# A change to a kernel

A Trainium2 kernel in raw Bass. Each change is traced through the code before it is run; then its result is given, and at the end why.

## The inputs

From the reference program:

~~~python
kernel_name = 'mk_flamingo_gated_d1_seqx_r4_1c551d'
~~~

The reference program's inputs, by name, type and shape:

~~~text
x: float32 [32, 128, 256]
ctx_768: float32 [32, 128, 192]
g_xattn: float32 [1]
g_ffn: float32 [1]
L0_xattn_Wq: float32 [256, 1024]
L0_xattn_Wk: float32 [192, 1024]
L0_xattn_Wv: float32 [192, 1024]
L0_xattn_Wo: float32 [1024, 256]
L0_xattn_bo: float32 [256]
L0_ffn_gate_w: float32 [8, 256]
L0_ffn_fc1_w: float32 [8, 1024, 256]
L0_ffn_fc1_b: float32 [8, 1, 1024]
L0_ffn_fc2_w: float32 [8, 1024, 256]
L0_ffn_fc2_b: float32 [8, 1, 256]
~~~

## The kernel

This version passes the check below. Parts that the changes do not touch are left out, as marked.

~~~python
import concourse.bass as bass
from concourse import mybir
from contextlib import ExitStack
P = 128
B, S, D, DE = 32, 128, 256, 192
HEADS, DH = 16, 64
INNER = HEADS * DH
E, H = 8, 1024
N = B * S
CAP = 2 * ((N + E - 1) // E)
EPS = 1e-5
SCALE = 1.0 / 8.0
GB = 4
NG = B // GB
TOK = GB * S
NP = HEADS // 2
DK = D // P
HALF = INNER // 2
R2 = DE - P
HK = H // P
EH = CAP // P
W = D + 2
BIG = 65536.0
V_AHEAD = 2
ROUND_UP = (20480 - 18464) // 4
LINE_UP = 64 // 4
def pass_gate(eng, sem):
    eng.sem_inc(sem, 1)
class Route:
    def __init__(self, sb, tag, nb, u32):
        self.nb = nb
        self.logits, self.top, self.topi = sb(f"logits{tag}", [P, nb, E]), sb(f"top{tag}", [P, nb, E]), sb(f"topi{tag}", [P, nb, E], u32)
        self.choice, self.gdiff = sb(f"choice{tag}", [P, 2, nb]), sb(f"gdiff{tag}", [P, nb])
        self.mask, self.before = sb(f"mask{tag}", [P, 2, nb + 1, E]), sb(f"before{tag}", [P, 2, nb + 1, E])
        self.place, self.loc = sb(f"place{tag}", [P, 3, nb, E]), sb(f"loc{tag}", [P, 3, nb])
        self.late, self.slot = sb(f"late{tag}", [P, 2, nb]), sb(f"slot{tag}", [P, 2, nb])
        self.slots = sb(f"slots{tag}", [P, 2, nb], u32)
class Steps:
    def __init__(self, eng, sem):
        self.eng, self.sem, self.base, self.n = eng, sem, 0, 0
    def mark(self, ins):
        ins.then_inc(self.sem, 1)
        self.n += 1
        return self.n
    def after(self, n=None):
        self.eng.wait_ge(self.sem, self.base + (self.n if n is None else n))
    def enter(self, base):
        self.base, self.n = base, 0
STEPS = NG * NP
MISC = {2: ["O0", "O1"], 3: ["XA", "XB"], 4: ["LT"], 5: ["LX"], 6: ["PR"]}
QUAD = 32
def misc_of(u):
    g, j = divmod(u, NP)
    if j == NP - 1:
        return ["FA", "FB"] if g < NG - 1 else []
    if g == 0:
        return ["GC"] if j == 5 else []
    return MISC.get(j, [])
def gated_block(nc, x, ctxT, g_x, g_f, wq, wk, wv, wo, bo, gateT, fc1T, fc1b, fc2, fc2b, out):
    f32 = mybir.dt.float32
    disp = nc.dram_tensor("disp", [E * CAP, W], f32, kind="Internal").ap()
# ... lines 62 to 64 left out
    with ExitStack() as keep:
        def sem(name):
            return keep.enter_context(nc.semaphore(name))
        fixed = keep.enter_context(nc.sbuf_tensor("fixed", [P, W + 2], f32))
        blank, tanh_g = fixed[:, 0:W], fixed[:, W:W + 2]
        taken = keep.enter_context(nc.sbuf_tensor("taken", [P, 2, 2, E], f32))
        ident = keep.enter_context(nc.sbuf_tensor("ident", [P, P], f32))
        first = keep.enter_context(nc.sbuf_tensor("first", [P, E, EH], f32))
        keep.enter_context(nc.sbuf_tensor("round_up", [P, ROUND_UP], f32))
        w1_raw = keep.enter_context(nc.sbuf_tensor("w1_raw", [P, DK, H], f32))
        w2_raw = keep.enter_context(nc.sbuf_tensor("w2_raw", [P, HK, D], f32))
        w1_split = [keep.enter_context(nc.sbuf_tensor(f"w1_split{n}", [P, DK, H], mybir.dt.float32r)) for n in range(2)]
        w2_split = [keep.enter_context(nc.sbuf_tensor(f"w2_split{n}", [P, HK, D], mybir.dt.float32r)) for n in range(2)]
        s_e0_lo = sem("e0_lo")
# ... lines 79 to 82 left out
        with ExitStack() as ctx:
            experts(nc, ctx, block, sem, out_rows, disp, fc1T, fc1b, fc2, fc2b, shared)
def keep_warm(nc, bank, lhsT, rhs, count):
    for _ in range(count):
        nc.tensor.matmul(bank[:, 0:rhs.shape[-1]], lhsT, rhs, start=True, stop=True)
def load_expert(sp, fc1T, fc2, e, w1_raw, w2_raw, done_sem):
    sp.dma_start(w1_raw[:, :, :], fc1T[bass.ds(e, 1), :, :].rearrange("o (k p) h -> p (o k) h", p=P)).then_inc(done_sem, 16)
    sp.dma_start(w2_raw[:, :, :], fc2[bass.ds(e, 1), :, :].rearrange("o (k p) d -> p (o k) d", p=P)).then_inc(done_sem, 16)
def attention(nc, ctx, block, sem, x_v, out_v, disp, ctxT, g_x, g_f, wq, wk, wv, wo, bo, gateT, fc1T, fc2, shared):
    f32, f32r, i32, u32 = mybir.dt.float32, mybir.dt.float32r, mybir.dt.int32, mybir.dt.uint32
    ALU, ACT, AX = mybir.AluOpType, mybir.ActivationFunctionType, mybir.AxisListType.X
    def sb(name, shape, dt=f32):
        return ctx.enter_context(nc.sbuf_tensor(name, shape, dt))
    s_e0_lo, first, blank, taken, tanh_g, ident, w1_raw, w2_raw, w1_split, w2_split = shared
    (wq_h, wq_l), (wo_h, wo_l) = w1_split, w2_split
    wk_h, wk_l, wk_d = (sb(n, [P, INNER], f32r) for n in ("wk_h", "wk_l", "wk_d"))
# ... lines 99 to 123 left out
    stats2, mv2, rstd2 = sb("stats2", [P, GB, 6]), sb("mv2", [P, GB, 2]), sb("rstd2", [P, GB])
    var1, var2, mhalf = sb("var1", [P, GB]), sb("var2", [P, GB]), sb("mhalf", [P, GB])
    shift1, shift2 = sb("shift1", [P, GB]), sb("shift2", [P, GB])
# ... lines 127 to 130 left out
    route = Route(sb, "", GB, u32)
    halves = [Route(sb, f"_half{h}", GB // 2, u32) for h in range(2)]
    pair_sum = sb("pair_sum", [P, 2, E])
    token = sb("token", [P, GB])
    rank = sb("rank", [P, E, EH])
    lower_half = sb("lower_half", [P, 1])
    def ps(name):
        return ctx.enter_context(nc.psum_tensor(name, [P, TOK], f32))
    key_bank, value_bank, query_bank, out_bank = ps("key_bank"), ps("value_bank"), ps("query_bank"), ps("out_bank")
    score = [ps("score0"), ps("score1")]
    probT = [ps("probT0"), ps("probT1")]
    (
        s_consts, s_wo_in, s_c_in, s_x_in, s_xr_in, s_small_in, s_w_hi,
        s_w_lo, s_tanh, s_bias_o, s_blank, s_q_ready, s_k_ready, s_v_ready, s_s_ready, s_pt_ready,
        s_av_ready, s_o_ready, s_xt_ready, s_lg_ready, s_pr_ready, s_packed, s_f_ready, s_at_hi,
        s_f_hi, s_q_done, s_k_done, s_v_done, s_pt_done0, s_pt_done1, s_at_split, s_f_split, s_negmax,
        s_exp, s_p_ready, s_o_done, s_xa_done, s_xb_done, s_lg_done, s_pr_done, s_first_done, s_stats1,
        s_rstd1, s_xn_ready, s_stats2, s_rstd2, s_xn2_ready, s_mask_ready, s_gdiff, s_gexp,
        s_slot_ready, s_blank_out, s_disp, s_disp_done, s_c_ready, s_xr_ready, s_x1_out, s_w_rest,
        s_dve_self, s_pool_self, s_dve_gate, s_pool_gate, s_e0_in, s_c0_hi, s_e0_hi, s_gc_ready, s_gc_done,
        s_shift, s_shift2, s_before, s_lt_ready, s_lt_done, s_second,
    ) = (sem("a_" + name) for name in (
        "consts", "wo_in", "c_in", "x_in", "xr_in", "small_in", "w_hi",
        "w_lo", "tanh", "bias_o", "blank", "q_ready", "k_ready", "v_ready", "s_ready", "pt_ready",
        "av_ready", "o_ready", "xt_ready", "lg_ready", "pr_ready", "packed", "f_ready", "at_hi",
        "f_hi", "q_done", "k_done", "v_done", "pt_done0", "pt_done1", "at_split", "f_split", "negmax",
        "exp", "p_ready", "o_done", "xa_done", "xb_done", "lg_done", "pr_done", "first_done", "stats1",
        "rstd1", "xn_ready", "stats2", "rstd2", "xn2_ready", "mask_ready", "gdiff", "gexp",
        "slot_ready", "blank_out", "disp", "disp_done", "c_ready", "xr_ready", "x1_out", "w_rest",
        "dve_self", "pool_self", "dve_gate", "pool_gate", "e0_in", "c0_hi", "e0_hi", "gc_ready", "gc_done",
        "shift", "shift2", "before", "lt_ready", "lt_done", "second",
    ))
    s_wv_in, s_wq_in, s_wk_in = ([sem(f"a_{n}_in{half}") for half in range(2)] for n in ("wv", "wq", "wk"))
    def misc_done(kind, g):
        return {
            "O0": (s_o_done, 2 * g - 1), "O1": (s_o_done, 2 * g), "XA": (s_xa_done, g), "XB": (s_xb_done, g),
            "LT": (s_lt_done, g), "LX": (s_lg_done, g), "PR": (s_pr_done, g), "GC": (s_gc_done, 1),
            "FA": (s_f_split, 2 * g + 3), "FB": (s_f_split, 2 * g + 4),
        }[kind]
    def query_bank_free(u):
        kinds = misc_of(u - 1) if u else []
        return misc_done(kinds[0], (u - 1) // NP) if kinds else (s_q_done, u)
    def last_bank(b):
        return (query_bank, value_bank, score[0], score[1])[b]
    def attended_bank(w):
        return key_bank if w == STEPS - 1 else out_bank
    @block.sync
    def _(sp):
        def load_x(g, dst, done_sem):
            sp.dma_start(rows[:, dst], x_v[:, bass.ds(g * GB, GB), :]).then_inc(done_sem, 16)
        def load_ctx(g):
            cols = bass.ds(g * TOK, TOK)
            sp.dma_start(c_raw[:, 0, :], ctxT[0:P, cols]).then_inc(s_c_in, 16)
            sp.dma_start(c_raw[0:R2, 1, :], ctxT[P:DE, cols]).then_inc(s_c_in, 16)
            sp.dma_start(c_raw[R2:P, 1, :], ctxT[P:DE, cols]).then_inc(s_c_in, 16)
        load_x(0, 0, s_x_in)
        load_ctx(0)
        def load_kv(w, dst, half, done_sem):
            cols = slice(half * HALF, (half + 1) * HALF)
            sp.dma_start(dst[:, 0:HALF], w[0:P, cols]).then_inc(done_sem, 16)
            sp.dma_start(dst[0:R2, HALF:INNER], w[P:DE, cols]).then_inc(done_sem, 16)
            sp.dma_start(dst[R2:P, HALF:INNER], w[P:DE, cols]).then_inc(done_sem, 16)
# ... lines 193 to 214 left out
        def store(g, whole):
            sp.wait_ge(s_stats2, whole)
            sp.dma_start(out_v[:, bass.ds(g * GB, GB), :], x1).then_inc(s_x1_out, 16)
        sp.wait_ge(s_c_ready, 1)
# ... lines 219 to 233 left out
        sp.wait_ge(s_x1_out, 16 * NG)
        sp.wait_ge(s_disp_done, NG + 1)
        sp.wait_ge(s_x_in, 16 * NG)
        sp.wait_ge(s_c_in, 48 * NG)
    @block.gpsimd
    def _(pool):
# ... lines 240 to 266 left out
        def copy(out_, in_):
            return nc.gpsimd.tensor_scalar(out_, in_, 1.0, 0.0, ALU.mult, ALU.add)
        def rstd(var_mv, var, r, ready, value, out_sem, b=slice(0, GB)):
            pool.wait_ge(ready, value)
            pass_gate(pool, s_pool_gate)
            me.mark(nc.gpsimd.tensor_scalar(var[:, b], var_mv[:, b, 1], EPS, None, ALU.add))
            me.after()
            nc.gpsimd.tensor_tensor(r[:, b], var[:, b], mhalf[:, b], ALU.pow).then_inc(out_sem, 1)
# ... lines 275 to 311 left out
        def add_bias(g):
            pool.wait_ge(s_xr_in, 16 * g)
            pool.wait_ge(s_bias_o, 1)
            for b in range(GB):
                last = nc.gpsimd.tensor_tensor(xr[:, b, :], xr[:, b, :], bias_o[:, :], ALU.add)
            last.then_inc(s_xr_ready, 1)
        def next_tokens():
            pass_gate(pool, s_pool_gate)
            me.mark(nc.gpsimd.tensor_scalar(token[:, :], token[:, :], float(TOK), None, ALU.add))
            me.after()
            pass_gate(pool, s_pool_gate)
        def row_ready(n):
            pool.wait_ge(s_xn2_ready, n)
            pool.wait_ge(s_gexp, n)
            pool.wait_ge(s_slot_ready, n)
            pool.wait_ge(s_packed, n)
            pass_gate(pool, s_pool_gate)
        def scatter(slots, rows_, j, b, landed=s_disp):
            pool.indirect_dma_start(
                out=disp[:, :], out_offset=bass.IndirectOffsetOnAxis(ap=slots[:, j, b:b + 1], axis=0),
                in_=rows_[:, b, :], in_offset=None, bounds_check=E * CAP - 1, oob_is_err=False).then_inc(landed, 16)
        def prepare(g):
            pool.wait_ge(s_disp_done, g)
            next_tokens()
            copy(packed[:, :, D], token[:, :]).then_inc(s_packed, 1)
            row_ready(g)
        def scatter_alone(g, j):
            for b in range(GB):
                pool.wait_ge(s_disp, 16 * (2 * GB * (g - 1) + GB * j + b))
                scatter(route.slots, packed, j, b)
        def scatter_last_but_one(g):
            for j in range(2):
                pool.wait_ge(s_disp, 16 * (2 * GB * (g - 1) + GB * j))
                for b in range(GB):
                    scatter(route.slots, packed, j, b)
        def dispatched(g):
            if isinstance(g, int) and g == 0:
                pool.wait_ge(s_blank_out, 16)
            else:
                pool.wait_ge(s_disp, 16 * 2 * GB * g)
            pool.sem_inc(s_disp_done, 1)
        def iteration(g, has_prev, has_next):
# ... lines 354 to 364 left out
                dispatched(g - 1)
            if has_prev:
                rstd(mv2, var2, rstd2, s_stats2, g, s_rstd2)
            if g < NG - 2:
                pool.wait_ge(s_k_ready, NP * (g + 1))
                split_ctx(g + 2)
            if g == 0:
                dispatched(0)
            if g == NG - 1:
                add_bias(NG)
                prepare(g)
                scatter_last_but_one(g)
        def finish():
            next_tokens()
            copy(packed_last[0][:, :, D], token[:, 0:2]).then_inc(s_packed, 1)
            rstd(mv2, var2, rstd2, s_stats2, NG, s_rstd2, slice(0, 2))
            dispatched(NG - 1)
            copy(packed_last[1][:, :, D], token[:, 2:4]).then_inc(s_packed, 1)
            rstd(mv2, var2, rstd2, s_stats2, NG + 1, s_rstd2, slice(2, 4))
            for h in range(2):
                row_ready(NG + h)
                for b in range(2):
                    scatter(halves[h].slots, packed_last[h], 1, b, s_second if h == 0 else s_disp)
                if h == 1:
                    pool.wait_ge(s_second, 32)
                for b in range(2):
                    scatter(halves[h].slots, packed_last[h], 0, b)
            pool.wait_ge(s_disp, 16 * (2 * GB * NG - 2))
            pool.sem_inc(s_disp_done, 1)
        pool.wait_ge(s_consts, 1)
        for g in range(NG):
            iteration(g, g > 0, g < NG - 1)
        finish()
    @block.tensor
    def _(pe):
        mm = nc.tensor.matmul
        pe.wait_ge(s_consts, 1)
        def query(u):
            c = slice((u % NP) * P, (u % NP + 1) * P)
            pe.wait_ge(*query_bank_free(u))
            if u % NP == 0:
                pe.wait_ge(s_f_split, 2 * (u // NP) + 2)
            if u == 0:
                pe.wait_ge(s_w_lo, 2)
            if u == NP // 2:
                pe.wait_ge(s_w_rest, 2)
            for k in range(DK):
                mm(query_bank[:, :], wq_h[:, k, c], xT_h[:, k, :], start=(k == 0), stop=False)
                mm(query_bank[:, :], wq_h[:, k, c], xT_l[:, k, :], start=False, stop=False)
                last = mm(query_bank[:, :], wq_l[:, k, c], xT_h[:, k, :], start=False, stop=(k == DK - 1))
# ... lines 415 to 431 left out
        def keys_rest(i):
            g, j = divmod(i, NP)
            c = slice(j * P, (j + 1) * P)
            mm(key_bank[:, :], wk_e[0:R2, c], c_d[g % 2][0:R2, :], start=False, stop=True).then_inc(s_k_ready, 1)
        def values_main(bank, i):
            g, n = divmod(i, NP)
# ... lines 438 to 447 left out
        def values_rest(bank, i):
            g, n = divmod(i, NP)
            b, half = n % GB, n // GB
            cols, keys = slice(half * HALF, (half + 1) * HALF), slice(b * P, (b + 1) * P)
            mm(bank[:, :], c_t[g % 2][R2:P, keys], wv_e[R2:P, cols], start=False, stop=True).then_inc(s_v_ready, 1)
        def front(bank, k):
            for b in range(GB):
                last = nc.tensor.transpose(bank[:, b * P:(b + 1) * P], xn[:, b, k * P:(k + 1) * P], ident[:, :])
            last.then_inc(s_f_ready, 1)
        def transpose_probs(w):
            for hh in range(2):
                pe.wait_ge(s_p_ready, 2 * w + hh + 1)
                pe.wait_ge((s_pt_done0, s_pt_done1)[hh], w)
                for b in range(GB):
                    last = nc.tensor.transpose(probT[hh][:, b * P:(b + 1) * P], probs[w % 2][:, hh * GB + b, :], ident[:, :])
                last.then_inc(s_pt_ready, 1)
        def weigh_values(w):
            g, j = divmod(w, NP)
            bank = attended_bank(w)
            pe.wait_ge(s_v_done, NP * g + GB * (j // GB + 1))
            pe.wait_ge(s_pt_done0, w + 1)
            pe.wait_ge(s_pt_done1, w + 1)
            for b in range(GB):
                for hh in range(2):
                    cols = slice((j % 4) * P + hh * DH, (j % 4) * P + (hh + 1) * DH)
                    last = mm(bank[hh * DH:(hh + 1) * DH, b * P:(b + 1) * P], v_sb[:, j // 4, b, cols],
                              pT[:, hh, b * P:(b + 1) * P], start=True, stop=True)
            last.then_inc(s_av_ready, 1)
        def scores(u):
            pe.wait_ge(s_q_done, u + 1)
            pe.wait_ge(s_k_done, u + 1)
            pe.wait_ge(s_exp, 2 * u)
            for b in range(GB):
                for hh in range(2):
                    r, t = slice(hh * DH, (hh + 1) * DH), slice(b * P, (b + 1) * P)
                    last = mm(score[hh][:, t], q_sb[r, t], k_sb[u % 2][r, t], start=True, stop=True)
                    if b == GB - 1:
                        last.then_inc(s_s_ready, 1)
# ... lines 486 to 497 left out
        def ranks(bank, r, n):
            o = bank[:, 0:2 * (r.nb + 1) * E]
            pe.wait_ge(s_mask_ready, n)
            mm(o, tri[:, :], r.mask[:, :, :, :].rearrange("p j b e -> p (j b e)"), start=True, stop=False)
            pe.wait_ge(s_before, n)
            mm(o, ones[:, :], r.before[:, :, :, :].rearrange("p j b e -> p (j b e)"), start=False, stop=True).then_inc(s_pr_ready, 1)
        def misc(kind, bank, g):
            if kind in ("O0", "O1"):
# ... lines 506 to 512 left out
            elif kind == "LT":
                pe.wait_ge(s_xa_done, g)
                pe.wait_ge(s_xb_done, g)
                for k in range(DK):
                    for b in range(GB):
                        last = mm(bank[QUAD * b:QUAD * b + E, 0:P], gate_sb[:, k, :], xn2T[:, k, b * P:(b + 1) * P],
                                  start=(k == 0), stop=(k == DK - 1))
                last.then_inc(s_lt_ready, 1)
            elif kind == "LX":
                pe.wait_ge(s_lt_done, g)
                nc.tensor.transpose(bank[:, 0:P], logitsT[:, :], ident[:, :]).then_inc(s_lg_ready, 1)
            elif kind == "GC":
# ... lines 525 to 539 left out
        for i, bank in ((0, value_bank), (1, key_bank)):
            values_main(bank, i)
            values_rest(bank, i)
        def step(u):
            kinds, w, i = misc_of(u), u - 2, u + V_AHEAD
            if w >= 0:
                transpose_probs(w)
            query(u)
            if u == 0:
                keys_main(0)
                keys_rest(0)
                pe.wait_ge(s_v_done, 1)
                values_main(value_bank, i)
                keys_main(1)
            else:
                if u + 1 < STEPS:
                    keys_main(u + 1)
                if i < STEPS:
                    pe.wait_ge(s_v_done, i)
                    values_main(value_bank, i)
            if kinds:
                pe.wait_ge(s_q_done, u + 1)
                misc(kinds[0], query_bank, u // NP)
            if kinds[1:]:
                pe.wait_ge(s_at_split, w)
                misc(kinds[1], out_bank, u // NP)
            if u + 1 < STEPS:
                keys_rest(u + 1)
            if i < STEPS:
                values_rest(value_bank, i)
            scores(u)
            if w >= 0:
                if kinds[1:]:
                    pe.wait_ge(*misc_done(kinds[1], u // NP))
                else:
                    pe.wait_ge(s_at_split, w)
                weigh_values(w)
        def wait_warm(count):
            keep_warm(nc, probT[1], wk_h[:, 0:P], wk_h[:, 0:TOK], count)
        def finish():
            def project_pairs(pairs, batches):
                for j in pairs:
                    pe.wait_ge(s_at_split, STEPS - NP + j + 1)
                    for b in batches:
                        o, t = last_bank(b)[:, 0:D], slice(b * P, (b + 1) * P)
                        mm(o, aT_h[:, j, t], wo_h[:, j, :], start=(j == 0), stop=False)
                        mm(o, aT_h[:, j, t], wo_l[:, j, :], start=False, stop=False)
                        last = mm(o, aT_l[:, j, t], wo_h[:, j, :], start=False, stop=(j == NP - 1))
                        if j == NP - 1 and b % 2 == 1:
                            last.then_inc(s_o_ready, 1)
            def transpose_x1(half):
                pe.wait_ge(s_o_done, 2 * NG - 1 + half)
                pe.wait_ge((s_pt_done0, s_pt_done1)[half], 8 * NG)
                for k in range(DK):
                    for b in range(2):
                        last = nc.tensor.transpose(probT[half][:, (2 * k + b) * P:(2 * k + b + 1) * P],
                                                   x1[:, 2 * half + b, k * P:(k + 1) * P], ident[:, :])
                last.then_inc(s_xt_ready, 1)
            def logits_half(half):
                pe.wait_ge(s_xa_done, NG + half)
                for b in (2 * half, 2 * half + 1):
                    for k in range(DK):
                        last = mm(out_bank[:, b * E:(b + 1) * E], xn2T[:, k, b * P:(b + 1) * P], gate_sb[:, k, :],
                                  start=(k == 0), stop=(k == DK - 1))
                last.then_inc(s_lg_ready, 1)
            early, late = (0, 1), (2, 3)
            transpose_probs(STEPS - 2)
            pe.wait_ge(s_v_done, STEPS)
            project_pairs((0, 1), early)
            pe.wait_ge(s_at_split, STEPS - 2)
            weigh_values(STEPS - 2)
            project_pairs((2, 3, 4, 5), early)
            transpose_probs(STEPS - 1)
            project_pairs((6,), early)
            pe.wait_ge(s_exp, 16 * NG)
            project_pairs((0,), late)
            weigh_values(STEPS - 1)
            project_pairs((1, 2), late)
            project_pairs((7,), early)
            project_pairs((3, 4), late)
            transpose_x1(0)
            project_pairs((5, 6), late)
            logits_half(0)
            project_pairs((7,), late)
            ranks(key_bank, halves[0], NG)
            transpose_x1(1)
            logits_half(1)
            pe.wait_ge(s_pr_done, NG)
            ranks(key_bank, halves[1], NG + 1)
            wait_warm(60)
        for u in range(STEPS):
            step(u)
        finish()
    @block.scalar
    def _(act):
        def high(out_, in_, scale=1.0):
            return nc.scalar.activation(out_, in_, ACT.Copy, scale=scale)
        act.wait_ge(s_c_in, 48)
        high(c_h[0][:, :], c_raw[:, 0, :])
        high(c_t[0][:, :], c_raw[:, 1, :]).then_inc(s_c0_hi, 1)
        act.wait_ge(s_shift, 1)
        for b in range(GB):
            last = nc.scalar.activation(xn[:, b, :], xn[:, b, :], ACT.Identity, bias=shift1[:, b:b + 1], scale=rstd1[:, b:b + 1])
        last.then_inc(s_xn_ready, 1)
        act.wait_ge(s_wv_in[0], 48)
        high(wv_h[:, 0:HALF], wv_raw[0][:, 0:HALF])
        high(wv_d[:, 0:HALF], wv_raw[0][:, HALF:INNER]).then_inc(s_w_hi, 1)
        for k in range(DK):
            act.wait_ge(s_f_ready, k + 1)
            high(xT_h[:, k, :], (query_bank, out_bank)[k][:, :]).then_inc(s_f_hi, 1)
        act.wait_ge(s_wq_in[0], 16)
        high(wq_h[:, :, 0:HALF], w1_raw[:, :, 0:HALF]).then_inc(s_w_hi, 1)
# ... lines 652 to 654 left out
        for b, bank in enumerate((value_bank, key_bank)):
            act.wait_ge(s_v_ready, b + 1)
            high(v_sb[:, 0, b, :], bank[:, :]).then_inc(s_v_done, 1)
        def normalise_x1(batches, dst, ready, n):
            act.wait_ge(ready, n)
            for i, b in enumerate(batches):
                last = nc.scalar.activation(dst[:, i, 0:D], x1[:, b, :], ACT.Identity, bias=shift2[:, b:b + 1], scale=rstd2[:, b:b + 1])
            last.then_inc(s_xn2_ready, 1)
        def gates():
            act.wait_ge(s_small_in, 64)
            nc.scalar.activation(tanh_g[:, :], tanh_g[:, :], ACT.Tanh).then_inc(s_tanh, 1)
        def attention_high(w):
            act.wait_ge(s_av_ready, w + 1)
            high(aT_h[:, w % NP, :], attended_bank(w)[:, :]).then_inc(s_at_hi, 1)
        def exponentials(w, hh):
            act.wait_ge(s_negmax, 2 * w + 1 + hh)
            for b in range(GB):
                c = hh * GB + b
                last = nc.scalar.activation(probs[w % 2][:, c, :], score[hh][:, b * P:(b + 1) * P], ACT.Exp,
                                            bias=negmax[:, w % 2, c:c + 1], accum_out=sums[:, w % 2, c:c + 1])
            last.then_inc(s_exp, 1)
        def keys_out(i):
            act.wait_ge(s_k_ready, i + 1)
            high(k_sb[i % 2][:, :], key_bank[:, :]).then_inc(s_k_done, 1)
        def values_out(i):
            g, n = divmod(i, NP)
            act.wait_ge(s_v_ready, i + 1)
            if g > 0 and n % GB == 0:
                act.wait_ge(s_av_ready, NP * (g - 1) + GB * (n // GB + 1))
            high(v_sb[:, n // GB, n % GB, :], value_bank[:, :]).then_inc(s_v_done, 1)
        def step(u):
            g, kinds = u // NP, misc_of(u)
            if u > 0:
                exponentials(u - 1, 0)
            if u > 2:
                attention_high(u - 3)
            act.wait_ge(s_q_ready, u + 1)
            high(q_sb[:, :], query_bank[:, :], SCALE).then_inc(s_q_done, 1)
            if u > 0:
                exponentials(u - 1, 1)
            if "XA" in kinds:
                act.wait_ge(s_xt_ready, 2 * g - 1)
                high(xn2T[:, 0, :], query_bank[:, :]).then_inc(s_xa_done, 1)
            if "LT" in kinds:
                act.wait_ge(s_lt_ready, g)
                high(logitsT[:, :], query_bank[:, 0:P]).then_inc(s_lt_done, 1)
            if "PR" in kinds:
                act.wait_ge(s_gdiff, g)
                act.wait_ge(s_disp_done, g)
                nc.scalar.activation(packed[:, :, D + 1], route.gdiff[:, :], ACT.Exp).then_inc(s_gexp, 1)
            if "FA" in kinds:
                for k in range(DK):
                    act.wait_ge(s_f_ready, 2 * g + 3 + k)
                    high(xT_h[:, k, :], (query_bank, out_bank)[k][:, :]).then_inc(s_f_hi, 1)
            if u == 0:
                keys_out(0)
            if u + 1 < STEPS:
                keys_out(u + 1)
            if u + V_AHEAD < STEPS:
                values_out(u + V_AHEAD)
            if "PR" in kinds:
                normalise_x1(range(GB), packed, s_shift2, g)
            if u == 1:
                gates()
        def finish():
            attention_high(STEPS - 3)
            for hh in range(2):
                exponentials(STEPS - 1, hh)
            attention_high(STEPS - 2)
            attention_high(STEPS - 1)
            act.wait_ge(s_e0_in, 32)
            for k in range(DK):
                high(wq_h[:, k, :], w1_raw[:, k, :]).then_inc(s_e0_hi, 1)
            for half in range(2):
                act.wait_ge(s_xt_ready, 2 * (NG - 1) + 1 + half)
                high(xn2T[:, :, half * 2 * P:(half + 1) * 2 * P],
                     probT[half][:, :].rearrange("p (k t) -> p k t", k=DK)).then_inc(s_xa_done, 1)
                if half == 1:
                    act.wait_ge(s_o_ready, 2 * NG)
                    high(wo_h[:, :, :], w2_raw[:, :, :]).then_inc(s_e0_hi, 1)
                normalise_x1((2 * half, 2 * half + 1), packed_last[half], s_shift2, NG + half)
                act.wait_ge(s_gdiff, NG + half)
                nc.scalar.activation(packed_last[half][:, :, D + 1], halves[half].gdiff[:, :], ACT.Exp).then_inc(s_gexp, 1)
        for u in range(STEPS):
            step(u)
        finish()
    @block.vector
    def _(dve):
        me = Steps(dve, s_dve_self)
        V = nc.vector
        def low(out_, full, high_):
            return V.tensor_tensor(out_, full, high_.bitcast(f32), ALU.subtract)
        def row_stats(src, st, batches):
            for b in batches:
                last = me.mark(V.bn_stats(st[:, b, :], src[:, b, :]))
            return last
        def stats(src, st, mv, out_sem):
            whole_stats(row_stats(src, st, range(GB)), st, mv, out_sem)
        def whole_stats(n, st, mv, out_sem, batches=range(GB)):
            me.after(n)
            pass_gate(dve, s_dve_gate)
            for b in batches:
                last = V.bn_aggr(mv[:, b, :], st[:, b, :])
            last.then_inc(out_sem, 1)
        def normalise(dst, src, mv, r, out_sem, batches=range(GB)):
            for b in batches:
                last = V.tensor_scalar(dst[:, b, :], src[:, b, :], mv[:, b, 0:1], r[:, b:b + 1], ALU.subtract, ALU.mult)
            last.then_inc(out_sem, 1)
# ... lines 763 to 765 left out
        V.scalar_tensor_tensor(out=shift1[:, :], in0=mv1[:, :, 0], scalar=-1.0, in1=rstd1[:, :], op0=ALU.mult,
                               op1=ALU.mult).then_inc(s_shift, 1)
        def low_kv(raw, l, h, d, e, r):
            low(l[:, 0:HALF], raw[:, 0:HALF], h[:, 0:HALF])
            low(e[r, 0:HALF], raw[r, HALF:INNER], d[r, 0:HALF]).then_inc(s_w_lo, 1)
        dve.wait_ge(s_w_hi, 1)
        low_kv(wv_raw[0], wv_l, wv_h, wv_d, wv_e, slice(R2, P))
        for k in range(DK):
            dve.wait_ge(s_f_hi, k + 1)
            low(xT_l[:, k, :], (query_bank, out_bank)[k][:, :], xT_h[:, k, :]).then_inc(s_f_split, 1)
        dve.wait_ge(s_w_hi, 2)
        low(wq_l[:, :, 0:HALF], w1_raw[:, :, 0:HALF], wq_h[:, :, 0:HALF]).then_inc(s_w_lo, 1)
# ... lines 778 to 807 left out
        def gate_logits(r, n, batches):
            dve.wait_ge(s_rstd2, n)
            V.scalar_tensor_tensor(out=shift2[:, batches], in0=mv2[:, batches, 0], scalar=-1.0, in1=rstd2[:, batches], op0=ALU.mult,
                                   op1=ALU.mult).then_inc(s_shift2, 1)
            V.tensor_tensor(r.gdiff[:, :], r.gdiff[:, :], rstd2[:, batches], ALU.mult).then_inc(s_gdiff, 1)
        def route_counts(r, n, bank):
            dve.wait_ge(s_pr_ready, n)
            pr = bank[:, 0:2 * (r.nb + 1) * E].rearrange("p (j b e) -> p j b e", j=2, b=r.nb + 1)
            V.tensor_tensor(r.place[:, 0:2], pr[:, :, 0:r.nb, :], taken[:, (n + 1) % 2].unsqueeze(2).to_broadcast([P, 2, r.nb, E]),
                            ALU.add)
            V.tensor_tensor(taken[:, n % 2], pr[:, :, r.nb, :], taken[:, (n + 1) % 2], ALU.add).then_inc(s_pr_done, 1)
        def route_slots(r, n, landed):
            dve.wait_ge(s_pr_done, n)
            i = me.mark(V.tensor_tensor(r.place[:, 0:2], r.place[:, 0:2], r.mask[:, :, 0:r.nb, :], ALU.mult))
            i = me.mark(V.tensor_tensor(r.place[:, 2], r.mask[:, 1, 0:r.nb, :],
                                        taken[:, n % 2, 0, :].unsqueeze(1).to_broadcast([P, r.nb, E]), ALU.mult))
            me.after(i)
            i = me.mark(V.tensor_reduce(r.loc[:, :, :], r.place[:, :, :, :], axis=AX, op=ALU.add))
            me.after(i)
            i = me.mark(V.tensor_tensor(r.loc[:, 2, :], r.loc[:, 2, :], r.loc[:, 1, :], ALU.add))
            i = me.mark(V.tensor_tensor(r.slot[:, 0, :], r.slot[:, 0, :], r.loc[:, 0, :], ALU.add))
            i = me.mark(V.tensor_tensor(r.slot[:, 1, :], r.slot[:, 1, :], r.loc[:, 1, :], ALU.subtract))
            me.after(i)
            i = me.mark(V.tensor_scalar(r.late[:, :, :], r.loc[:, 0:3:2, :], float(CAP), BIG, ALU.is_ge, ALU.mult))
            me.after(i)
            if landed:
                dve.wait_ge(s_disp_done, landed)
            V.tensor_tensor(r.slots[:, :, :], r.slot[:, :, :], r.late[:, :, :], ALU.add).then_inc(s_slot_ready, 1)
        def attention_low(w):
            dve.wait_ge(s_at_hi, w + 1)
            low(aT_l[:, w % NP, :], attended_bank(w)[:, :], aT_h[:, w % NP, :]).then_inc(s_at_split, 1)
        def maxima(w):
            for hh in range(2):
                dve.wait_ge(s_s_ready, 2 * w + 1 + hh)
                V.tensor_reduce(negmax[:, w % 2, hh * GB:(hh + 1) * GB],
                                score[hh][:, :].rearrange("p (i k) -> p i k", i=GB), axis=AX, op=ALU.max,
                                negate=True).then_inc(s_negmax, 1)
        def probs_out(w):
            for hh, pt_done in enumerate((s_pt_done0, s_pt_done1)):
                dve.wait_ge(s_pt_ready, 2 * w + 1 + hh)
                V.tensor_copy(pT[:, hh, :], probT[hh][:, :]).then_inc(pt_done, 1)
        def scale_probs(w, hh):
            c = slice(hh * GB, (hh + 1) * GB)
            dve.wait_ge(s_exp, 2 * w + 1 + hh)
            n = me.mark(V.reciprocal(rsum[:, c], sums[:, w % 2, c]))
            me.after(n)
            V.tensor_tensor(probs[w % 2][:, c, :], probs[w % 2][:, c, :],
                            rsum[:, c].unsqueeze(2).to_broadcast([P, GB, P]), ALU.mult).then_inc(s_p_ready, 1)
        def residual_start(g):
            dve.wait_ge(s_xr_ready, g)
            if g > 1:
                dve.wait_ge(s_x1_out, 16 * g - 16)
                dve.wait_ge(s_xn2_ready, g - 1)
        def residual(g, bank, n):
            dve.wait_ge(s_o_ready, 2 * g - 1 + n)
            V.scalar_tensor_tensor(out=x1[:, 2 * n:2 * n + 2, :], in0=bank[:, :].rearrange("p (b d) -> p b d", b=2),
                                   scalar=tanh_g[:, 0:1], in1=xr[:, 2 * n:2 * n + 2, :], op0=ALU.mult,
                                   op1=ALU.add).then_inc(s_o_done, 1)
            dve.wait_ge(s_o_done, 2 * g - 1 + n)
            return row_stats(x1, stats2, (2 * n, 2 * n + 1))
        def step(u):
            g, j = divmod(u, NP)
            has_prev, has_next = g > 0, g < NG - 1
            if u > 0:
                maxima(u - 1)
            if u > 1:
                probs_out(u - 2)
            if u > 0:
                scale_probs(u - 1, 0)
            if u > 2:
                attention_low(u - 3)
            if u > 0:
                scale_probs(u - 1, 1)
            if has_next and j == (1 if has_prev else 3):
                dve.wait_ge(s_x_in, 16 * g + 32)
                row_stats(xn, stats1, (0, 1))
            if has_next and j == (2 if has_prev else 4):
                whole_stats(row_stats(xn, stats1, (2, 3)), stats1, mv1, s_stats1)
            if has_next and j == (4 if has_prev else 6):
                dve.wait_ge(s_rstd1, g + 2)
                normalise(xn, xn, mv1, rstd1, s_xn_ready)
            if u == 4:
                dve.wait_ge(s_tanh, 1)
                V.tensor_scalar(bias_o[:, :], bias_o[:, :], tanh_g[:, 0:1], None, ALU.mult).then_inc(s_bias_o, 1)
            if has_next and j == NP - 1:
                for k in range(DK):
                    dve.wait_ge(s_f_hi, 2 * g + 3 + k)
                    low(xT_l[:, k, :], (query_bank, out_bank)[k][:, :], xT_h[:, k, :]).then_inc(s_f_split, 1)
            if has_prev and j == 2:
                residual_start(g)
                residual(g, query_bank, 0)
                whole_stats(residual(g, out_bank, 1), stats2, mv2, s_stats2)
            if has_prev and j == 3:
                dve.wait_ge(s_xt_ready, 2 * g)
                V.tensor_copy(xn2T[:, 1, :], out_bank[:, :]).then_inc(s_xb_done, 1)
            if has_prev and j == 5:
                route_masks(route, g, query_bank[:, 0:P].rearrange("p (b c) -> p b c", b=GB)[:, :, 0:E])
                gate_logits(route, g, slice(0, GB))
            if g == 0 and j == 5:
                dve.wait_ge(s_gc_ready, 1)
                for k in range(DK):
                    last = V.scalar_tensor_tensor(out=gate_sb[:, k, :], in0=query_bank[:, 0:E], scalar=-1.0 / D, in1=gate_sb[:, k, :],
                                                  op0=ALU.mult, op1=ALU.add)
                last.then_inc(s_gc_done, 1)
            if has_prev and j == 6:
                route_counts(route, g, query_bank)
            if has_prev and j == 7:
                route_slots(route, g, g)
        def finish():
            maxima(STEPS - 1)
            probs_out(STEPS - 2)
            attention_low(STEPS - 3)
            for hh in range(2):
                scale_probs(STEPS - 1, hh)
            attention_low(STEPS - 2)
            probs_out(STEPS - 1)
            attention_low(STEPS - 1)
            residual_start(NG)
            def residual_half(half):
                dve.wait_ge(s_o_ready, 2 * NG - 1 + half)
                for b in (2 * half, 2 * half + 1):
                    last = V.scalar_tensor_tensor(out=x1[:, b, :], in0=last_bank(b)[:, 0:D], scalar=tanh_g[:, 0:1], in1=xr[:, b, :],
                                                  op0=ALU.mult, op1=ALU.add)
                last.then_inc(s_o_done, 1)
            def stats_half(half):
                both = (2 * half, 2 * half + 1)
                dve.wait_ge(s_o_done, 2 * NG - 1 + half)
                whole_stats(row_stats(x1, stats2, both), stats2, mv2, s_stats2, both)
            def choose_half(half):
                both = slice(2 * half, 2 * half + 2)
                route_masks(halves[half], NG + half, out_bank[:, 2 * half * E:(2 * half + 2) * E].rearrange("p (b e) -> p b e", b=2))
                if half == 0:
                    dve.wait_ge(s_c_ready, NG)
                else:
                    dve.wait_ge(s_disp_done, NG)
                gate_logits(halves[half], NG + half, both)
            def first_low(k):
                dve.wait_ge(s_e0_hi, k + 1)
                return low(wq_l[:, k, :], w1_raw[:, k, :], wq_h[:, k, :])
            residual_half(0)
            first_low(0)
            stats_half(0)
            choose_half(0)
            residual_half(1)
            stats_half(1)
            route_counts(halves[0], NG, key_bank)
            route_slots(halves[0], NG, 0)
            choose_half(1)
            route_counts(halves[1], NG + 1, key_bank)
            route_slots(halves[1], NG + 1, 0)
            V.tensor_tensor(first[:, :, :], rank[:, :, :],
                            taken[:, (NG + 1) % 2, 0, :].unsqueeze(2).to_broadcast([P, E, EH]), ALU.is_lt).then_inc(s_first_done, 1)
            dve.wait_ge(s_disp_done, NG + 1)
            first_low(1).then_inc(s_e0_lo, 1)
            dve.wait_ge(s_e0_hi, 3)
            low(wo_l[:, :, :], w2_raw[:, :, :], wo_h[:, :, :]).then_inc(s_e0_lo, 1)
            dve.wait_ge(s_first_done, 1)
        for u in range(STEPS):
            step(u)
        finish()
def experts(nc, ctx, block, sem, out_rows, disp, fc1T, fc1b, fc2, fc2b, shared):
    f32, f32r, i32, u32 = mybir.dt.float32, mybir.dt.float32r, mybir.dt.int32, mybir.dt.uint32
    ALU, ACT, AX = mybir.AluOpType, mybir.ActivationFunctionType, mybir.AxisListType.X
    def sb(name, shape, dt=f32):
        return ctx.enter_context(nc.sbuf_tensor(name, shape, dt))
    s_e0_lo, first, blank, taken, tanh_g, ident, w1_raw, w2_raw, w1_split, w2_split = shared
    w1_h, w1_l = [w1_split[0], sb("w1_h1", [P, DK, H], f32r)], [w1_split[1], sb("w1_l1", [P, DK, H], f32r)]
    w2_h, w2_l = [w2_split[0], sb("w2_h1", [P, HK, D], f32r)], [w2_split[1], sb("w2_l1", [P, HK, D], f32r)]
    eo = [sb(f"eo_{n}", [P, GB, D]) for n in range(2)]
    rT_h, rT_l = sb("rT_h", [P, DK, TOK], f32r), sb("rT_l", [P, DK, TOK], f32r)
# ... lines 978 to 989 left out
    def ps(name):
        return ctx.enter_context(nc.psum_tensor(name, [P, TOK], f32))
    up = [ps("up0"), ps("up1")]
# ... lines 993 to 1007 left out
    EB = 2
    TURNS = E // EB
    @block.sync
    def _(sp):
        def load_bias(e, par):
            sp.dma_start(b1[par][:, :], fc1b[bass.ds(e, 1), :, :].rearrange("o p m -> p (o m)")).then_inc(biases[par], 16)
            sp.dma_start(b2[par][:, :], fc2b[bass.ds(e, 1), 0, :].to_broadcast([P, D])).then_inc(biases[par], 16)
        def step(e, nxt, par, first=False):
            if first:
                sp.wait_ge(s_e0_lo, 2)
            else:
                sp.wait_ge(s_w_lo, e)
            load_expert(sp, fc1T, fc2, nxt, w1_raw, w2_raw, s_w_in)
            if not first:
                sp.wait_ge(s_shares_b2, 2 * e)
            load_bias(nxt, 1 - par)
            for half in range(2):
                n = 2 * e + half
                sp.wait_ge(s_meta, n + 1)
                load_rows(nxt, half)
        def load_rows(e, half):
            src = disp_v[bass.ds(e, 1), half * TOK:(half + 1) * TOK, :]
            sp.dma_start(rows[half][:, :, :], src.rearrange("o (i p) w -> p (o i) w", p=P)).then_inc(rows_in[half], 16)
# ... lines 1031 to 1049 left out
        def scatter(n, e, par, half):
            if half == 0 and not (isinstance(e, int) and e == 0):
                for done in scatters:
                    pool.wait_ge(done, 16 * GB * e)
            for i in range(GB):
                pool.wait_ge(s_meta, n + 1)
                pool.wait_ge(s_eo_ready, GB * n + i + 1)
                pass_gate(pool, s_pool_gate)
                pool.indirect_dma_start(
                    out=out_rows[:, :], out_offset=bass.IndirectOffsetOnAxis(
                        ap=index[half][:, i:i + 1], axis=0),
                    in_=eo[half][:, i, :], in_offset=None, bounds_check=N - 1, oob_is_err=False,
                    compute_op=ALU.add).then_inc(scatters[half], 16)
        def step(e, par):
            for half in range(2):
                scatter(2 * e + half, e, par, half)
        step(0, 0)
        step(1, 1)
        for t in range(1, TURNS):
            for i in range(EB):
                step(EB * t + i, i)
        for done in scatters:
            pool.wait_ge(done, 16 * GB * E)
    @block.tensor
    def _(pe):
        mm = nc.tensor.matmul
        def transpose_rows(loads, half):
            pe.wait_ge(rows_in[half], loads)
            for k in range(DK):
                for b in range(GB):
                    last = nc.tensor.transpose(rT[k][:, b * P:(b + 1) * P], rows[half][:, b, k * P:(k + 1) * P], ident[:, :])
                last.then_inc(s_rt_ready, 1)
        def group(n, e, par, half):
            for m in range(HK):
                if not (isinstance(n, int) and n == 0 and m < 2):
                    pe.wait_ge(s_hid, 8 * n + m - 1)
                if m == 0:
                    pe.wait_ge(s_rt_split, 2 * n + 2)
                    if isinstance(e, int) and e == 0:
                        pe.wait_ge(s_e0_lo, 2)
                    else:
                        pe.wait_ge(s_w_lo, e)
                c = slice(m * P, (m + 1) * P)
                for k in range(DK):
                    mm(up[m % 2][:, :], w1_h[par][:, k, c], rT_h[:, k, :], start=(k == 0), stop=False)
                    mm(up[m % 2][:, :], w1_h[par][:, k, c], rT_l[:, k, :], start=False, stop=False)
                    last = mm(up[m % 2][:, :], w1_l[par][:, k, c], rT_h[:, k, :], start=False, stop=(k == DK - 1))
                last.then_inc(s_up_ready, 1)
            transpose_rows(16 * (e + 1) if half == 0 else 16 * (e + 2), 1 - half)
            for k, i in [(k, i) for tiles in ((0, 1), (2,), (3,)) for k in range(HK) for i in tiles]:
                if i == 0:
                    pe.wait_ge(s_hid_split, 8 * n + k + 1)
                if k == 0 and not (isinstance(n, int) and n == 0):
                    pe.wait_ge(s_eo_ready, 4 * n - 3 + i)
                t = slice(i * P, (i + 1) * P)
                o = down[i][:, 0:D]
                mm(o, hid_h[:, k, t], w2_h[par][:, k, :], start=(k == 0), stop=False)
                mm(o, hid_h[:, k, t], w2_l[par][:, k, :], start=False, stop=False)
                last = mm(o, hid_l[:, k, t], w2_h[par][:, k, :], start=False, stop=(k == HK - 1))
                if k == HK - 1:
                    last.then_inc(s_down_ready, 1)
        def wait_warm(count):
            keep_warm(nc, down[0], w1_h[0][:, 0, 0:P], w1_h[0][:, 0, 0:TOK], count)
        transpose_rows(16, 0)
# ... lines 1114 to 1120 left out
    def _(act):
        def split_high(e, par):
            act.wait_ge(s_w_in, 32 * e)
            nc.scalar.activation(w1_h[par][:, :, :], w1_raw[:, :, :], ACT.Copy).then_inc(s_w_hi, 1)
            nc.scalar.activation(w2_h[par][:, :, :], w2_raw[:, :, :], ACT.Copy).then_inc(s_w_hi, 1)
        def high_rows(n):
            for k in range(DK):
                act.wait_ge(s_rt_ready, 2 * n + k + 1)
                nc.scalar.activation(rT_h[:, k, :], rT[k][:, :], ACT.Copy).then_inc(s_rt_hi, 1)
        def group(n, e, par, half):
            if half == 0:
                act.wait_ge(biases[par], 16 * (e - par) + 32)
            for m in range(HK):
                act.wait_ge(s_up_ready, 8 * n + m + 1)
                if not (isinstance(n, int) and n == 0 and m < 2):
                    act.wait_ge(s_hid_split, 8 * n + m - 1)
                nc.scalar.activation(hid[m % 2][:, :], up[m % 2][:, :], ACT.Relu, bias=b1[par][:, m:m + 1]).then_inc(s_hid, 1)
            high_rows(n + 1)
            if half == 0:
                split_high(e + 1, 1 - par)
            act.wait_ge(s_meta, n + 1)
            if n > 0:
                act.wait_ge(s_eo_ready, GB * n)
            for i in range(GB):
                last = nc.scalar.activation(shares_b2[:, i, :], b2[par][:, :], ACT.Copy, scale=gate[half][:, i:i + 1])
            last.then_inc(s_shares_b2, 1)
# ... lines 1147 to 1153 left out
    def _(dve):
        me = Steps(dve, s_dve_self)
        V = nc.vector
# ... lines 1157 to 1171 left out
        def low_rows(n):
            for k in range(DK):
                dve.wait_ge(s_rt_hi, 2 * n + k + 1)
                V.tensor_tensor(rT_l[:, k, :], rT[k][:, :], rT_h[:, k, :].bitcast(f32), ALU.subtract).then_inc(s_rt_split, 1)
        def split_low(e, par):
            dve.wait_ge(s_w_hi, 2 * e - 1)
            V.tensor_tensor(w1_l[par][:, :, :], w1_raw[:, :, :], w1_h[par][:, :, :].bitcast(f32), ALU.subtract)
            dve.wait_ge(s_w_hi, 2 * e)
            V.tensor_tensor(w2_l[par][:, :, :], w2_raw[:, :, :], w2_h[par][:, :, :].bitcast(f32),
                            ALU.subtract).then_inc(s_w_lo, 1)
        def group(n, e, par, half):
            if half == 0:
                dve.wait_ge(biases[par], 16 * (e - par) + 32)
            meta(n, e, half)
            for m in range(HK):
                dve.wait_ge(s_hid, 8 * n + m + 1)
                V.tensor_copy(hid_h[:, m, :], hid[m % 2][:, :]).then_inc(s_hid_hi, 1)
                dve.wait_ge(s_hid_hi, 8 * n + m + 1)
                V.tensor_tensor(hid_l[:, m, :], hid[m % 2][:, :], hid_h[:, m, :].bitcast(f32),
                                ALU.subtract).then_inc(s_hid_split, 1)
            low_rows(n + 1)
            if half == 0:
                split_low(e + 1, 1 - par)
            dve.wait_ge(s_shares_b2, n + 1)
            for i in range(GB):
                dve.wait_ge(s_down_ready, 4 * n + i + 1)
                V.scalar_tensor_tensor(out=eo[half][:, i, :], in0=down[i][:, 0:D], scalar=gate[half][:, i:i + 1],
                                       in1=shares_b2[:, i, :], op0=ALU.mult, op1=ALU.add).then_inc(s_eo_ready, 1)
# ... lines 1200 to 1205 left out
def kernel(**inputs):
# ... lines 1207 to 1226 left out
    args = [nc.dram_tensor(k, v.shape, _mybir.dt.from_np(v.dtype), kind="ExternalInput").ap() for k, v in arrays.items()]
    out = nc.dram_tensor("out_dram", (B, S, D), _mybir.dt.float32, kind="ExternalOutput").ap()
# ... lines 1229 to 1232 left out
~~~

## The check

Each version is built for the chip and then run in the instruction-level simulator with its race detector on. The run must end, and the outputs must be finite and agree with the reference within bounds. A version can fail by a data race, a semaphore race, a deadlock, NaN or inf, wrong values, a read of memory that it has not written, or a refusal by the build. The simulator fills memory that was never written with NaN and refuses most reads of bytes that still belong to an earlier tile.

## Change 1, to the kernel above

~~~diff
--- before.py
+++ after.py
@@ -148,7 +148,7 @@
         s_rstd1, s_xn_ready, s_stats2, s_rstd2, s_xn2_ready, s_mask_ready, s_gdiff, s_gexp,
         s_slot_ready, s_blank_out, s_disp, s_disp_done, s_c_ready, s_xr_ready, s_x1_out, s_w_rest,
         s_dve_self, s_pool_self, s_dve_gate, s_pool_gate, s_e0_in, s_c0_hi, s_e0_hi, s_gc_ready, s_gc_done,
-        s_shift, s_shift2, s_before, s_lt_ready, s_lt_done, s_second,
+        s_shift, s_shift2, s_before, s_lt_ready, s_lt_done, s_second, s_beat,
     ) = (sem("a_" + name) for name in (
         "consts", "wo_in", "c_in", "x_in", "xr_in", "small_in", "w_hi",
         "w_lo", "tanh", "bias_o", "blank", "q_ready", "k_ready", "v_ready", "s_ready", "pt_ready",
@@ -158,7 +158,7 @@
         "rstd1", "xn_ready", "stats2", "rstd2", "xn2_ready", "mask_ready", "gdiff", "gexp",
         "slot_ready", "blank_out", "disp", "disp_done", "c_ready", "xr_ready", "x1_out", "w_rest",
         "dve_self", "pool_self", "dve_gate", "pool_gate", "e0_in", "c0_hi", "e0_hi", "gc_ready", "gc_done",
-        "shift", "shift2", "before", "lt_ready", "lt_done", "second",
+        "shift", "shift2", "before", "lt_ready", "lt_done", "second", "beat",
     ))
     s_wv_in, s_wq_in, s_wk_in = ([sem(f"a_{n}_in{half}") for half in range(2)] for n in ("wv", "wq", "wk"))
     def misc_done(kind, g):
@@ -380,15 +380,18 @@
             rstd(mv2, var2, rstd2, s_stats2, NG, s_rstd2, slice(0, 2))
             dispatched(NG - 1)
             copy(packed_last[1][:, :, D], token[:, 2:4]).then_inc(s_packed, 1)
-            rstd(mv2, var2, rstd2, s_stats2, NG + 1, s_rstd2, slice(2, 4))
             for h in range(2):
                 row_ready(NG + h)
                 for b in range(2):
                     scatter(halves[h].slots, packed_last[h], 1, b, s_second if h == 0 else s_disp)
-                if h == 1:
+                pool.sem_inc(s_beat, 1)
+                if h == 0:
+                    rstd(mv2, var2, rstd2, s_stats2, NG + 1, s_rstd2, slice(2, 4))
+                else:
                     pool.wait_ge(s_second, 32)
                 for b in range(2):
                     scatter(halves[h].slots, packed_last[h], 0, b)
+                pool.sem_inc(s_beat, 1)
             pool.wait_ge(s_disp, 16 * (2 * GB * NG - 2))
             pool.sem_inc(s_disp_done, 1)
         pool.wait_ge(s_consts, 1)
@@ -574,8 +577,8 @@
                 else:
                     pe.wait_ge(s_at_split, w)
                 weigh_values(w)
-        def wait_warm(count):
-            keep_warm(nc, probT[1], wk_h[:, 0:P], wk_h[:, 0:TOK], count)
+        def wait_warm(bank, count):
+            keep_warm(nc, bank, wk_h[:, 0:P], wk_h[:, 0:TOK], count)
         def finish():
             def project_pairs(pairs, batches):
                 for j in pairs:
@@ -618,15 +621,24 @@
             project_pairs((7,), early)
             project_pairs((3, 4), late)
             transpose_x1(0)
-            project_pairs((5, 6), late)
+            project_pairs((5,), late)
             logits_half(0)
-            project_pairs((7,), late)
+            project_pairs((6, 7), late)
+            wait_warm(query_bank, 2)
             ranks(key_bank, halves[0], NG)
+            wait_warm(query_bank, 8)
             transpose_x1(1)
+            wait_warm(query_bank, 3)
             logits_half(1)
+            wait_warm(query_bank, 5)
             pe.wait_ge(s_pr_done, NG)
             ranks(key_bank, halves[1], NG + 1)
-            wait_warm(60)
+            wait_warm(query_bank, 6)
+            for i, count in ((2, 8), (3, 9), (4, 7)):
+                pe.wait_ge(s_beat, i)
+                wait_warm(query_bank, count)
+            pe.wait_ge(s_disp_done, NG + 1)
+            wait_warm(query_bank, 12)
         for u in range(STEPS):
             step(u)
         finish()
@@ -948,10 +960,10 @@
             first_low(0)
             stats_half(0)
             choose_half(0)
+            route_counts(halves[0], NG, key_bank)
+            route_slots(halves[0], NG, 0)
             residual_half(1)
             stats_half(1)
-            route_counts(halves[0], NG, key_bank)
-            route_slots(halves[0], NG, 0)
             choose_half(1)
             route_counts(halves[1], NG + 1, key_bank)
             route_slots(halves[1], NG + 1, 0)
@@ -1079,9 +1091,24 @@
                 for b in range(GB):
                     last = nc.tensor.transpose(rT[k][:, b * P:(b + 1) * P], rows[half][:, b, k * P:(k + 1) * P], ident[:, :])
                 last.then_inc(s_rt_ready, 1)
+        def first_up():
+            c = [slice(m * P, (m + 1) * P) for m in range(2)]
+            pe.wait_ge(s_e0_lo, 1)
+            for k in range(DK):
+                pe.wait_ge(s_rt_hi, k + 1)
+                for m in range(2):
+                    mm(up[m][:, :], w1_h[0][:, k, c[m]], rT_h[:, k, :], start=(k == 0), stop=False)
+                    mm(up[m][:, :], w1_l[0][:, k, c[m]], rT_h[:, k, :], start=False, stop=False)
+                pe.wait_ge(s_rt_split, k + 1)
+                for m in range(2):
+                    last = mm(up[m][:, :], w1_h[0][:, k, c[m]], rT_l[:, k, :], start=False, stop=(k == DK - 1))
+                    if k == DK - 1:
+                        last.then_inc(s_up_ready, 1)
         def group(n, e, par, half):
-            for m in range(HK):
-                if not (isinstance(n, int) and n == 0 and m < 2):
+            if n == 0:
+                first_up()
+            for m in range(2 if n == 0 else 0, HK):
+                if n > 0 or m >= 2:
                     pe.wait_ge(s_hid, 8 * n + m - 1)
                 if m == 0:
                     pe.wait_ge(s_rt_split, 2 * n + 2)
~~~

### Trace

1. Diff, hunk by hunk.
 - `s_beat` is added to the names and to the unpacking, one entry each.
 - Pool `finish`: `rstd(..., NG + 1, ..., slice(2, 4))` moves between the two scatter pairs of h=0; `s_beat` is raised after each pair.
 - PE `wait_warm` takes a bank.
 - PE `finish`: `logits_half(0)` comes before pair 6; warm matmuls go to `query_bank`; new waits on `s_pr_done` (kept), `s_beat` 2, 3, 4 and `s_disp_done` NG+1.
 - DVE `finish`: `route_counts`/`route_slots` of half 0 move ahead of `residual_half(1)` and `stats_half(1)`.
 - Experts, PE: `first_up()` does m=0,1 of n=0, touching `up[0]`, `up[1]`, `w1_h[0]`, `w1_l[0]`, `rT_h`, `rT_l`; the loop starts at m=2 for n=0.

2. Names and counts. In both lists the last entry pairs as `s_second, s_beat` with `"second", "beat"`. Pool raises `s_beat` once per pair over two h: 4 in all. PE waits for 2, 3, 4, and only Pool increments it, by `sem_inc` in its own program order, so each value has a single meaning. `s_disp_done` receives `dispatched(0)` to `dispatched(7)`, 8 increments, plus the final one: 9 = NG+1, which is what PE awaits.

3. Can Pool and DVE now wait on each other? Pool reaches `row_ready(8)` before the half-1 `rstd`.
 - It needs `s_xn2_ready` 8 and `s_gexp` 8 (ACT half 0), `s_slot_ready` 8 (DVE) and `s_packed` 8 (already issued by Pool).
 - ACT half 0 needs `s_xt_ready` 15, `s_shift2` 8 and `s_gdiff` 8. The last two come from `choose_half(0)`, which waits `s_rstd2` 8, raised by Pool's first `rstd` before the loop.
 - DVE's `route_slots(halves[0], 8, 0)` needs `s_pr_ready` 8 from PE's `ranks(key_bank, halves[0], NG)`. Before it PE needs `s_o_done` 15 (`residual_half(0)`), `s_xa_done` 8 (ACT half 0) and `s_at_split` 64.
 - None of these depends on half 1 or on `s_rstd2` 9. Half 0 completes.

4. Half 1. DVE proceeds to `residual_half(1)`, waiting `s_o_ready` 16, which PE raises at j=7, b=3 of `project_pairs((6, 7), late)`, ahead of the ranks. Then `s_o_done` 16 frees `transpose_x1(1)`; ACT raises `s_xa_done` 9; `logits_half(1)` runs; `stats_half(1)` raises `s_stats2` 9, so Pool's moved `rstd` gives `s_rstd2` 9. `choose_half(1)` needs `s_disp_done` 8, raised by Pool before the h loop. PE's `ranks(halves[1])` precedes its `s_beat` waits, so slots for half 1 do not depend on them. The chain has no cycle.

5. Moved `rstd`: are its slices shared? It writes `var2[:, 2:4]` and `rstd2[:, 2:4]` and reads `mv2[:, 2:4, 1]`. `gate_logits` of half 0 reads columns 0:2. The intermediate var write is marked and awaited by `me.after()` before the pow. Scatter order, and the targets `s_second` and `s_disp`, are the same sequence as before; h=1 still waits `s_second` 32 before its first-choice rows.

6. Is `query_bank` free for the warm matmuls? `last_bank(0)` is `query_bank`; its last reader is DVE's `residual_half(0)`. The op for b=0 precedes the b=1 op carrying `.then_inc(s_o_done, 1)`, and the Trainium skill states that the VectorE queue is strict FIFO with increments firing on completion. PE waited `s_o_done` 15 in `transpose_x1(0)`, before the first warm. Nothing in the printed finishes reads `query_bank` afterwards, so bank collisions there are excluded. Width is 512 fp32, one bank; the matmul is a start-and-stop group of its own.

7. The other banks under the new order.
 - `logits_half(0)` writes `out_bank`, which held `attended_bank(62)`. `project_pairs((6,), early)` already waited `s_at_split` 63, and the (7,) early call waited 64, so ACT and DVE are done with it.
 - `logits_half(1)` rewrites that bank only after `s_xa_done` 9, behind `s_o_done` 16, behind `residual_half(1)`, behind `choose_half(0)` on DVE: the half-0 read of `out_bank` is complete.
 - `key_bank` is released by `s_at_split` 64; the second `ranks` waits `s_pr_done` 8.
 - `probT[1]` is no longer used for warming; for that bank `transpose_x1(1)` has its `s_pt_done1` wait.

8. SBUF under the DVE move. `wo_h` is overwritten by ACT after `s_o_ready` 16, PE's last `wo_h` reader. `taken`: half 0 reads `taken[:, 1]` and writes `taken[:, 0]`; `route_slots` waits `s_pr_done` 8 before reading index 0, and half 1 writes index 1 later. `r.slot` and `r.mask` come from `route_masks` (left out); the read of `r.slot` follows several `me.after` waits on later DVE marks, and the mask passed through PE's `s_pr_ready`. The half-0 scatter buffers are distinct from half 1's.

9. Warm operand `wk_h`: read to the end of PE's attention stream, after `s_disp_done` 9. Do experts tensors overlay those bytes? The lines between the phases are left out. The old `wait_warm(60)` also read `wk_h` after PE's final wait with no signal behind it, so the new reads have the same ordering edges towards the experts phase: whatever orders the old read orders this one.

10. `first_up`. For k=0: wait `s_e0_lo` 1. That is raised by `first_low(1)`, with `first_low(0)` earlier on DVE, each after the `s_e0_hi` of its ACT high part, so `w1_h[0]` (`wq_h`) and `w1_l[0]` (`wq_l`) are written. `s_rt_hi` 1 covers `rT_h[:, 0]`; `s_rt_split` 1 covers `rT_l[:, 0]`. For k=1 the values are 2 and 2. Each bank gets start at its first matmul (k=0), then all three products per k, six matmuls, stop at the last. The two open groups lie in different banks, so one start does not clear the other's bits. `s_up_ready` goes to 1 for m=0, then 2 for m=1, as ACT expects with `8 * n + m + 1`. m=2 waits `s_hid` 1, so `up[0]` is read first; m=3 waits 2.

11. Prior use of the `up` banks. If they lie on attention banks, DVE's readers (`route_counts`, `residual_half`) all precede the `s_e0_lo` increment, and ACT's half-1 `probT[1]` read precedes the `s_xa_done` 9 that PE awaited.

12. A removed wait: for n=0 the branch `if m == 0` never runs, so PE no longer waits `s_e0_lo` 2. Who protects `w2_h[0]` and `w2_l[0]` in the down matmuls of n=0? Each k first waits `s_hid_split` k+1. That increment sits on a DVE instruction later in DVE's stream than `low(wo_l...)`, which itself waited `s_e0_hi` 3 from ACT's `wo_h` write. FIFO completion on DVE therefore carries both halves of w2. `s_rt_split` 2 is awaited inside `first_up`. For n=1, e=0, the m=0 branch runs with `s_e0_lo` 2.

13. Weighing. The riskiest accesses are the warm writes into `query_bank`, closed by `pe.wait_ge(s_o_done, 2 * NG - 1 + half)`, and the w2 read without `s_e0_lo` 2, closed by `pe.wait_ge(s_hid_split, 8 * n + k + 1)`. No cycle, miscount or open bank access was found; the hidden phase boundary is the remaining doubt. The forecast is a pass.

Verdict before the run: it passes the check (chance of passing: 88 in 100).

### Result

The version passed the check. It also gave the right result on a Trainium2 chip.

## Why change 1 passed

A near version failed with a semaphore race:

~~~text
SemaphoreRace: PE (I-5522) waits for semaphore $153 a_disp >= 912, which can be met by Pool (I-736) (incremented it to 848), Pool (I-739) (incremented it to 864), Pool (I-742) (incremented it to 880), Pool (I-745) (incremented it to 896), Pool (I-777) (incremented it to 912) and also by Pool (I-736) (incremented it to 848), Pool (I-739) (incremented it to 864), Pool (I-742) (incremented it to 880), Pool (I-745) (incremented it to 896), Pool (I-780) (incremented it to 928): on hardware the wait may pass after either.
~~~

From that version to this one:

~~~diff
--- before.py
+++ after.py
@@ -149,5 +149,5 @@
         s_slot_ready, s_blank_out, s_disp, s_disp_done, s_c_ready, s_xr_ready, s_x1_out, s_w_rest,
         s_dve_self, s_pool_self, s_dve_gate, s_pool_gate, s_e0_in, s_c0_hi, s_e0_hi, s_gc_ready, s_gc_done,
-        s_shift, s_shift2, s_before, s_lt_ready, s_lt_done, s_second,
+        s_shift, s_shift2, s_before, s_lt_ready, s_lt_done, s_second, s_beat,
     ) = (sem("a_" + name) for name in (
         "consts", "wo_in", "c_in", "x_in", "xr_in", "small_in", "w_hi",
@@ -159,5 +159,5 @@
         "slot_ready", "blank_out", "disp", "disp_done", "c_ready", "xr_ready", "x1_out", "w_rest",
         "dve_self", "pool_self", "dve_gate", "pool_gate", "e0_in", "c0_hi", "e0_hi", "gc_ready", "gc_done",
-        "shift", "shift2", "before", "lt_ready", "lt_done", "second",
+        "shift", "shift2", "before", "lt_ready", "lt_done", "second", "beat",
     ))
     s_wv_in, s_wq_in, s_wk_in = ([sem(f"a_{n}_in{half}") for half in range(2)] for n in ("wv", "wq", "wk"))
@@ -385,4 +385,5 @@
                 for b in range(2):
                     scatter(halves[h].slots, packed_last[h], 1, b, s_second if h == 0 else s_disp)
+                pool.sem_inc(s_beat, 1)
                 if h == 0:
                     rstd(mv2, var2, rstd2, s_stats2, NG + 1, s_rstd2, slice(2, 4))
@@ -391,4 +392,5 @@
                 for b in range(2):
                     scatter(halves[h].slots, packed_last[h], 0, b)
+                pool.sem_inc(s_beat, 1)
             pool.wait_ge(s_disp, 16 * (2 * GB * NG - 2))
             pool.sem_inc(s_disp_done, 1)
@@ -633,9 +635,9 @@
             ranks(key_bank, halves[1], NG + 1)
             wait_warm(query_bank, 6)
-            for i in range(6):
-                pe.wait_ge(s_disp, 16 * (2 * GB * (NG - 1) + i + 1))
-                wait_warm(query_bank, 4)
+            for i, count in ((2, 8), (3, 9), (4, 7)):
+                pe.wait_ge(s_beat, i)
+                wait_warm(query_bank, count)
             pe.wait_ge(s_disp_done, NG + 1)
-            wait_warm(query_bank, 10)
+            wait_warm(query_bank, 12)
         for u in range(STEPS):
             step(u)
~~~

The spot that could most easily have broken is the pacing of the late warm matmuls on PE. Each needs a signal from Pool's last scatters. The near version took it from `pe.wait_ge(s_disp, 16 * (2 * GB * (NG - 1) + i + 1))`. For i=0 that is 16 * 57 = 912.

Pool issues the two first-choice scatters of half 0 with no wait between them, and both raise `s_disp` by 16. The message says 912 can be met with I-777 or with I-780 on top of 848 to 896, so the wait names no single scatter. The Trainium skill's page on DMA agrees: when two DMAs in flight share a semaphore, the later one's early engine increments can fill the count.

This version waits on `s_beat`, raised only by `pool.sem_inc(s_beat, 1)`, four times in Pool's own program order, so 2, 3 and 4 each have one meaning. A beat does not say that the rows of the pair just scattered have landed, and the matmuls behind it need none: they read `wk_h` and write `query_bank`. Landing is still taken from the full count, `pool.wait_ge(s_disp, 16 * (2 * GB * NG - 2))`, 992, before the last `s_disp_done`.

The deciding rule, that a wait must not be reachable by an increment that is ordered neither after the wait nor after the increments it counted, fits the message.

The trace in hindsight. The forecast was right. Step 2 decided it: "Pool raises `s_beat` once per pair over two h: 4 in all", and only Pool's `sem_inc` raises it. Step 13 then named `query_bank` and w2 as the riskiest, although the near run broke on the pacing semaphore. Recount: `s_disp_done` 9, `s_o_done` 15 and 16, `s_at_split` 64, `s_hid` 1 and 2 all agree with the code.

Step 2's eight `dispatched` calls rest partly on left-out lines of `iteration`, step 8 partly on `route_masks`, and step 9 on the unseen phase boundary, argued only from the old `wait_warm(60)`. The pass in the simulator settles step 9's doubt there, and the right chip result is one observation, not proof of the ordering.

To carry over. When an engine is to be paced by another's scatters, check whether the awaited count lies among increments of DMAs in flight together; a count raised by the issuing engine's `sem_inc` in its program order has one meaning, but says nothing about landed data of scatters that the engine has not waited for.
